# A change to a kernel

A Trainium2 kernel in raw Bass. Each change is traced through the code before it is run; then its result is given, and at the end why.

## The inputs

From the reference program:

~~~python
kernel_name = 'mk_gnn_resnorm_d4_gnn_r64_7ea764'
~~~

The reference program's inputs, by name, type and shape:

~~~text
x: float32 [50000, 96]
src: int32 [25000]
dst: int32 [25000]
edge_attr_17: float32 [25000, 17]
L0_gnn_W1: float32 [96, 17]
L0_gnn_b1: float32 [96]
L0_gnn_W2: float32 [96, 96]
L0_gnn_b2: float32 [96]
L0_gnn_Ws: float32 [96, 96]
L0_gnn_bs: float32 [96]
L0_gnn_Wn: float32 [96, 96]
L0_gnn_bn: float32 [96]
L3_gnn_W1: float32 [96, 96]
L3_gnn_b1: float32 [96]
L3_gnn_W2: float32 [96, 96]
L3_gnn_b2: float32 [96]
L3_gnn_prelu_a: float32 [96]
~~~

## The kernel

This version passes the check below. Parts that the changes do not touch are left out, as marked.

~~~python
from contextlib import ExitStack
import concourse.bass as bass
import numpy as np
from concourse import mybir
fp32 = mybir.dt.float32
bf16 = mybir.dt.bfloat16
i32 = mybir.dt.int32
ALU = mybir.AluOpType
ACT = mybir.ActivationFunctionType
AXX = mybir.AxisListType.X
N, E, D, ED = 50000, 25000, 96, 17
P = 128
EP = P - 1
U = 8
H = U // 2
NI = -(-(-(-E // EP)) // U)
NT = NI * U
# ... lines 18 to 20 left out
REST = E - FULL * EP
PAD = 65000.0
BIG = 1 << 20
TROWS = P * NT
LO = 256
HP = 98
NODES = HP * 2 * LO
MAGIC = 12582912.0
MF = 8
F_IN, F_OUT, F_DEND, F_SSTART, F_L2, F_L1 = range(6)
R_KEY, R_COL, R_W, R_L1, R_TGT = range(5)
NP_ = 125
NJ = N // NP_
J = 8
NG = NJ // J
ZROWS = LO
# ... lines 37 to 40 left out
def hold(eng, sem, value, turns):
    eng.wait_ge(sem, value)
    eng.sem_inc(turns, 1)
class Signal:
    def __init__(self, sem, first):
        self.sem, self.at = sem, first
class Chain:
    def __init__(self, eng, sem):
        self.eng, self.sem, self.n = eng, sem, 0
# ... lines 50 to 53 left out
class Program:
    def __init__(self, nc, ctx, ins, out):
        self.nc, self.ctx, self.i, self.out = nc, ctx, ins, out
        self.turns = self.sem("turns_pool")
        self.turns_act = self.sem("turns_act")
        self.turns_dve = self.sem("turns_dve")
        self.turns_sp = self.sem("turns_sp")
# ... lines 61 to 63 left out
    def sem(self, name):
        return self.ctx.enter_context(self.nc.semaphore(name))
    def shared(self, name, dma=False, pool_dma=False):
        if name not in self.counters:
            self.counters[name] = Signal(self.sem(name), 0 if pool_dma else 16 if dma else 1)
            if not pool_dma:
                self.fresh.append(self.counters[name])
        return self.counters[name]
    def start(self, eng):
        for s in self.fresh:
            eng.sem_inc(s.sem, s.at)
        self.fresh = []
    def dram(self, name, shape, dt=fp32):
        return self.nc.dram_tensor(name, shape, dt).ap()
    def build(self):
        nc, ctx = self.nc, self.ctx
        def sb(name, shape, dt=fp32):
            return ctx.enter_context(nc.sbuf_tensor(name, shape, dt))
        self.bank = [ctx.enter_context(nc.psum_tensor(f"bank{b}", [P, 512], fp32)) for b in range(8)]
        self.ident = sb("ident", [P, P])
        self.src_i = sb("src_i", [P, NT], i32)
        self.dst_i = sb("dst_i", [P, NT], i32)
# ... lines 86 to 95 left out
        self.l1 = [sb(f"l1_{k}", [P, NT], i32) for k in range(2)]
# ... lines 97 to 99 left out
        self.brow_d = self.dram("brow_d", [NT, P])
        self.brow_s = self.dram("brow_s", [NT, P])
        self.srow = self.dram("srow", [NT, P])
        self.hrow = self.dram("hrow", [NT, P])
        self.meta = self.dram("meta", [NODES, MF])
        self.rec = self.dram("rec", [TROWS, MF])
        self.agg_d = self.dram("agg_d", [N, D])
        self.agg_s = self.dram("agg_s", [N, D])
        self.x1 = self.dram("x1", [N, D])
        self.tab1 = self.dram("tab1", [2 * TROWS + ZROWS, D])
        self.tab2 = self.dram("tab2", [2 * TROWS + N, D])
        self.xp = self.dram("xp", [P, NT * D])
        self.x3 = self.dram("x3", [N, D])
        self.z1 = self.dram("z1", [N, D])
# ... lines 114 to 151 stand in the diff
            self.passes("l3a", "plain", self.z1)
            self.dense("d3")
            self.passes("l3b", "plain", self.z2)
        self.dense("d4")
    def load_edges(self):
        nc, i = self.nc, self.i
        with ExitStack() as s:
            def tmp(name, shape, dt=fp32):
                return s.enter_context(nc.sbuf_tensor(name, shape, dt))
# ... lines 161 to 171 left out
            def _(pool):
                nc.gpsimd.memset(self.ident[:, :], 0.0).then_inc(identity, 1)
                pool.wait_ge(identity, 1)
                nc.gpsimd.affine_select(out=self.ident[:, :], in_=self.ident[:, :], compare_op=ALU.not_equal, fill=1.0,
                                        base=0, pattern=[[-1, P]], channel_multiplier=1).then_inc(identity, 1)
# ... lines 177 to 222 left out
            def _(pe):
                pe.wait_ge(identity, 2)
                pe.wait_ge(made, 1)
                for k in range(2):
                    for c in range(2):
                        nc.tensor.transpose(self.bank[2 * k + c][:, 0:CH], rowf[k][:, c, :],
                                            self.ident[0:CH, 0:CH]).then_inc(turned, 1)
# ... lines 230 to 232 left out
            def tmp(name, shape, dt=fp32):
                return s.enter_context(nc.sbuf_tensor(name, shape, dt))
# ... lines 235 to 261 left out
            def steps(eng, body):
                body(0, 0)
                with eng.Fori(0, (NI - 3) // 2) as k:
                    body(k * 2 + 1, 1)
                    body(k * 2 + 2, 0)
                body(NI - 2, 1)
                body(NI - 1, 0)
# ... lines 269 to 282 left out
                def body(n, b):
                    for u in range(U):
                        hold(pool, rounded.sem, rounded.at + n * U + (u + 1), self.turns)
                        if not (isinstance(n, int) and n * U + u < 2):
                            hold(pool, looked.sem, looked.at + n * U + (u - 1), self.turns)
                        nc.gpsimd.tensor_sub(fine[u % 2][:, :], snap[u % 2][:, :], coarse[u % 2][:, :]
                                             ).then_inc(split.sem, 1)
# ... lines 290 to 298 left out
                def body(n, b):
                    if not (isinstance(n, int) and n == 0):
                        sp.wait_ge(nears.sem, nears.at + n * U)
                        sp.sem_inc(self.turns_sp, 1)
                    if not (isinstance(n, int) and n == NI - 1):
                        load(n + 1, 1 - b)
# ... lines 305 to 424 left out
            def tmp(name, shape, dt=fp32):
                return s.enter_context(nc.sbuf_tensor(name, shape, dt))
# ... lines 427 to 450 left out
            def _(pe):
                for k in range(2):
                    pe.wait_ge(totals, k + 1)
                    nc.tensor.matmul(self.bank[2 + k][0:HP, 0:1], tri[:, :], cum[:, M - 1:M], start=True,
                                     stop=True).then_inc(offs, 1)
# ... lines 456 to 489 left out
            def _(sp):
                sp.wait_ge(made, 1)
                sp.dma_start(self.meta.rearrange("(p m) f -> p (m f)", p=HP),
                             record[:, :, :].rearrange("p m f -> p (m f)")).then_inc(stored, 16)
                sp.dma_start(self.dinv_n.rearrange("(p m) f -> p (m f)", p=HP), dinv[:, :]).then_inc(stored, 16)
                sp.wait_ge(stored, 32)
    def gather_rows(self, name, table, index, width, to, copy=None, clear=()):
# ... lines 497 to 537 left out
            def _(dve):
                if clear:
                    nc.vector.memset(zero[:, :], 0.0).then_inc(blank, 1)
                dve.sem_inc(moved.sem, 2)
                with dve.Fori(0, NI) as n:
                    for h in range(2):
                        for u in range(h * H, (h + 1) * H):
                            hold(dve, filled[u].sem, filled[u].at + n * 16 + 16, self.turns_dve)
                        nc.vector.tensor_copy(to[:, bass.ds((n * U + h * H) * width, H * width)],
                                              self.G[:, h * H * width:(h + 1) * H * width]).then_inc(moved.sem, 1)
            if copy is not None:
                @block.sync
                def _(sp):
                    sp.wait_ge(moved.sem, moved.at + 2 * NI + 2)
                    sp.dma_start(copy, to[:, :]).then_inc(stored.sem, 16)
                    sp.wait_ge(stored.sem, stored.at + 16)
        for u in range(U):
            filled[u].at += 16 * NI
        picked.at += 2 * NI
# ... lines 557 to 562 stand in the diff
            def tmp(name, shape, dt=fp32):
                return s.enter_context(nc.sbuf_tensor(name, shape, dt))
            valid, rank, a, b, c, edge = (tmp(n, [P, NT]) for n in ("valid", "rank", "wa", "wb", "wc", "edge"))
            record, blank = tmp("edge_record", [P, NT, MF]), tmp("blank_record", [P, NT, MF])
            row = tmp("record_row", [P, NT], i32)
            ring = tmp("record_ring", [P, U * MF])
            ms = self.ms[:, :].rearrange("p (t f) -> p t f", f=MF)
            md = self.md[:, :].rearrange("p (t f) -> p t f", f=MF)
# ... lines 571 to 576 left out
            def _(act):
                act.wait_ge(roots, 1)
                for x in (a, b, c):
                    nc.scalar.activation(x[:, :], x[:, :], ACT.Sqrt).then_inc(rooted, 1)
            @block.sync
            def _(sp):
# ... lines 583 to 588 stand in the diff
                link = Chain(dve, chain)
                link(v.memset(blank[:, :, :], 0.0))
# ... lines 591 to 642 left out
                with dve.Fori(1, NI) as n:
                    for h in range(2):
                        hold(dve, sent[h].sem, sent[h].at + n * 16 * H, self.turns_dve)
# ... lines 646 to 652 stand in the diff
                with pool.Fori(0, NI) as n:
                    for h in range(2):
# ... lines 655 to 658 left out
                        for u in range(h * H, (h + 1) * H):
                            nc.gpsimd.indirect_dma_start(
                                out=self.rec, out_offset=bass.IndirectOffsetOnAxis(ap=self.cur[:, u:u + 1], axis=0),
                                in_=ring[:, u * MF:(u + 1) * MF], in_offset=None, bounds_check=TROWS - 1,
# ... lines 663 to 669 stand in the diff
                return s.enter_context(nc.sbuf_tensor(name, shape, dt))
            got = tmp("records", [P, NT, MF])
            step = tmp("record_step", [P, NT])
            rowb = tmp("rowb_s", [CH, 2, P])
            landed, keyed, turned, made, stored, chain = (self.sem(f"order_{n}") for n in
# ... lines 675 to 680 stand in the diff
                sp.wait_ge(made, 1)
                sp.dma_start(self.brow_s.rearrange("(c p) q -> p c q", c=2), rowb[:, :, :]).then_inc(stored, 16)
                sp.wait_ge(stored, 16)
            @block.vector
            def _(dve):
# ... lines 686 to 703 left out
                dve.sem_inc(made, 1)
            @block.tensor
            def _(pe):
                pe.wait_ge(keyed, 1)
# ... lines 708 to 820 stand in the diff
        tables = {"power": self.tab1, "smooth": self.tab2}.get(mode)
        table_at = N if mode == "smooth" else 0
        first = {"mul": self.i["x"], "plain": table, "power": self.x1,
# ... lines 824 to 829 left out
        update, smooth = mode == "power", mode == "smooth"
# ... lines 831 to 834 left out
        landed = [self.shared(f"pass_landed{h}", True) for h in range(2)]
# ... lines 836 to 839 left out
        O, G = self.O, self.G
        U, H, NI = UP, UP // 2, NT // UP
        main, carry = self.bank[0:H], self.bank[H:H + 2]
        HD = H * D
# ... lines 844 to 852 left out
        def at_cols(start, size):
            return slice(start, start + size) if isinstance(start, int) else bass.ds(start, size)
        with ExitStack() as s:
            def tmp(n, shape, dt=fp32):
                return s.enter_context(nc.sbuf_tensor(f"{name}_{n}", shape, dt))
# ... lines 858 to 1095 left out
        gated.at += tiles * (mode == "mul")
        linked.at += 1 + 2 * smooth
        selfed.at += tiles * smooth
        for h in range(2):
            updated[h].at += K * NI * update
# ... lines 1101 to 1107 stand in the diff
        R4 = 4
        x2 = self.tab2[0:N, :]
        first = {"d0": i["x"], "d1": self.x1, "d2": x2, "d3": self.z1, "d4": self.z2}[kind]
        agg = self.agg_s if kind == "d1" else self.agg_d
        norm_to = {"d0": self.x1, "d1": x2, "d2": self.x3, "d4": self.out}.get(kind)
# ... lines 1113 to 1126 stand in the diff
        rows = lambda t: t.rearrange("(p j) d -> p (j d)", p=NP_)
        LMAX = 8
        def run(eng, parts):
            def turn(it, j):
# ... lines 1131 to 1142 left out
        with ExitStack() as s:
            def tmp(n, shape, dt=fp32):
                return s.enter_context(nc.sbuf_tensor(f"{kind}_{n}", shape, dt))
            X, A, Rr = tmp("X", [NP_, B * W]), tmp("A", [NP_, B * W]), tmp("R", [NP_, B * W])
            if normed:
                C, Q = tmp("C", [NP_, B * W]), tmp("Q", [NP_, B * W])
# ... lines 1149 to 1164 left out
            def v2(x, b):
                return x[:, b * W:(b + 1) * W]
            def v3(x, b):
                return v2(x, b).rearrange("p (j d) -> p j d", d=D)
# ... lines 1169 to 1172 left out
            def data(sg, g, b, m=1):
                return sg.at + (g - b) * (16 // B) * m + 16 * m
            def before(sg, g, b, m=1):
                return sg.at + (g - b) * (16 // B) * m
            if True:
                def load(g, b):
                    eng = nc.sync
                    hold(eng, read.sem, read.at + g + 1, self.turns_sp)
# ... lines 1181 to 1188 stand in the diff
                    cols = bass.ds(g * W, W) if not isinstance(g, int) else slice(g * W, (g + 1) * W)
                    eng.dma_start(rows(norm_to)[:, cols], v2(C, b)).then_inc(stored[b].sem, 16)
                def store_z(g, b):
                    eng = nc.sync
                    hold(eng, kept.sem, kept.at + g * 2 + 2 + 4, self.turns_sp)
                    cols = bass.ds(g * W, W) if not isinstance(g, int) else slice(g * W, (g + 1) * W)
# ... lines 1195 to 1197 left out
            def _(sp):
                n = 0
                with nc.allow_non_contiguous_dma(reason="weights are transposed once"):
# ... lines 1201 to 1213 left out
                    if conv:
                        weight(dinv[:, :], self.dinv_n[0:N, :].rearrange("(p j) a -> p (j a)", p=NP_))
                        weight(bias[:, :], i["c1" if kind == "d3" else "c2"].partition_broadcast(NP_))
# ... lines 1217 to 1224 stand in the diff
                for b in range(B):
                    groups = len(range(b, NG, B))
                    if normed:
                        sp.wait_ge(stored[b].sem, stored[b].at + 16 * groups)
                    if product_to is not None:
                        sp.wait_ge(zstored[b].sem, zstored[b].at + 16 * groups)
            mm_from = {"d0": 2, "d2": 7, "d3": 4}.get(kind)
            @block.tensor
            def _(pe):
# ... lines 1234 to 1238 left out
                def turn(g, b):
                    if kind == "d0":
                        pe.wait_ge(landed[b].sem, data(landed[b], g, b, 2))
                        sources = (X, A)
                    elif kind == "d2":
                        pe.wait_ge(divided.sem, divided.at + g + 1 + B)
                        sources = (C,)
                    else:
                        pe.wait_ge(active.sem, active.at + g + 1)
# ... lines 1248 to 1255 stand in the diff
                                                           src[:, c0:c0 + D], self.ident[0:NP_, 0:NP_])
                            last.then_inc(turned.sem, 1)
# ... lines 1258 to 1270 stand in the diff
                            if kind == "d0":
                                nc.tensor.matmul(o, xt[:, r:r + NP_], wa[:, :], start=True, stop=False)
                                last = nc.tensor.matmul(o, at_[:, r:r + NP_], wb[:, :], start=False, stop=True)
# ... lines 1274 to 1289 stand in the diff
                                                 ).then_inc(copied.sem, 1)
                            k += 1
                def square(g, b):
# ... lines 1293 to 1295 left out
                def root(g, b):
# ... lines 1297 to 1303 left out
                def keep(g, b):
                    b2 = b % 2
                    act.wait_ge(product.sem, product.at + g + 1 + 2)
                    act.wait_ge(zstored[b].sem, before(zstored[b], g, b))
                    for half in range(2):
# ... lines 1309 to 1319 stand in the diff
                    parts.append((mm_from, copy))
# ... lines 1321 to 1326 stand in the diff
                if kind == "d0":
                    nc.vector.memset(xt[D:D + 2, :], 1.0).then_inc(const.sem, 1)
                else:
                    dve.sem_inc(const.sem, 1)
                dve.sem_inc(read.sem, B)
                dve.sem_inc(spread.sem, B)
# ... lines 1333 to 1339 stand in the diff
                        done[0] += 1
                        ins.then_inc(inner.sem, 1)
                        dve.wait_ge(inner.sem, inner.at + g * steps + done[0])
# ... lines 1343 to 1355 left out
                    elif kind == "d1":
                        dve.wait_ge(scaled.sem, scaled.at + g + 1)
                        link(v.scalar_tensor_tensor(out=v2(Rr, b), in0=v2(X, b), scalar=1.0 + 0.1 / THETA,
                                                    in1=v2(A, b), op0=ALU.mult, op1=ALU.add))
                    elif kind == "d2":
# ... lines 1361 to 1383 stand in the diff
                def variance(g, b):
                    dve.wait_ge(squared.sem, squared.at + g + 1)
                    dve.wait_ge(rooted.sem, rooted.at + g + 1)
                    nc.vector.tensor_reduce(out=var[:, b * J:(b + 1) * J], in_=v3(Q, b), axis=AXX, op=ALU.add
                                            ).then_inc(spread.sem, 1)
                def invert(g, b):
# ... lines 1390 to 1408 stand in the diff
                        hold(pool, copied.sem, copied.at + g * 2 + 2, self.turns)
                    pool.wait_ge(summed.sem, summed.at + g + 1)
                    nc.gpsimd.tensor_tensor(out=v3(C, b), in0=v3(Rr, b), in1=per_row(mean, b), op=ALU.add
                                            ).then_inc(centred.sem, 1)
                def divide(g, b):
# ... lines 1414 to 1420 stand in the diff
        n_src = 2 if kind == "d0" else 1
# ... lines 1422 to 1428 stand in the diff
        copied.at += 2 * B + (2 * n_src * NG if mm_from is not None else 0)
        kept.at += 4 + 2 * NG * (product_to is not None)
        for sg in (summed, squared):
            sg.at += NG * normed
        for sg in (centred, divided):
            sg.at += (NG + B) * normed
        if mm_from is not None:
# ... lines 1436 to 1446 stand in the diff
    ins = dict(x=x, src=src, dst=dst, ea=edge_attr_17, W1=W1, b1=b1, W2=W2, b2=b2, Ws=Ws, bs=bs, Wn=Wn, bn=bn,
               V1=V1, c1=c1, V2=V2, c2=c2, prelu_a=prelu_a)
# ... lines 1449 to 1453 left out
def kernel(**inputs):
# ... lines 1455 to 1460 left out
    for name in _INS:
        a = _np.ascontiguousarray(inputs[name])
        arrays[f"in_{name}_dram"] = a
        args.append(nc.dram_tensor(f"in_{name}_dram", a.shape, _mybir.dt.from_np(a.dtype), kind="ExternalInput").ap())
    for i, (shape, dtype) in enumerate(_OUTS):
        dt = _mybir.dt.from_np(_np.dtype(dtype))
        args.append(nc.dram_tensor(f"out_{i}_dram", shape, dt, kind="ExternalOutput").ap())
# ... lines 1468 to 1470 left out
~~~

## The check

Each version is built for the chip and then run in the instruction-level simulator with its race detector on. The run must end, and the outputs must be finite and agree with the reference within bounds. A version can fail by a data race, a semaphore race, a deadlock, NaN or inf, wrong values, a read of memory that it has not written, or a refusal by the build. The simulator fills memory that was never written with NaN and refuses most reads of bytes that still belong to an earlier tile. The race detector takes semaphore waits and drains, with what follows from them, as order. Queue order serves between TensorE's matmuls and transposes, except in the row-tile case below; on another engine it does not order a compute instruction's write after an earlier compute instruction's read, whatever the distance. It also counts as data races, when nothing orders them, two engines on one PSUM bank and 32-partition quadrant, reads included; two matmuls from different row tiles of one tiling mode into one bank and quadrant; and two Pool instructions in which different Q7 cores both read or both write the same 16 partitions, the cores being counted from each operand's start partition. A wait on an engine's compute instruction covers its earlier compute instructions. Most reads of SBUF or PSUM bytes last written under another tensor's name are refused, padding included.

## Change 1, to the kernel above

~~~diff
--- before.py
+++ after.py
@@ -114,38 +114,33 @@
         self.z2 = self.dram("z2", [N, D])
         self.dinv_n = self.dram("dinv_n", [NODES, 1])
         with ExitStack() as s:
-            def tmp(name, shape, dt=fp32):
-                return s.enter_context(nc.sbuf_tensor(name, shape, dt))
-            self.src_f = tmp("src_f", [P, NT])
-            self.load_edges()
-            self.cnt = tmp("cnt", [P, NT])
-            self.ms = tmp("ms", [P, NT * MF])
-            self.md = tmp("md", [P, NT * MF])
-            self.count_edges()
-            self.gather_rows("ms", self.meta, self.src_i, MF, self.ms, clear=(
-                (self.agg_d, NP_), (self.agg_s, NP_), (self.tab1[2 * TROWS:2 * TROWS + ZROWS, :], P)))
-            self.gather_rows("md", self.meta, self.dst_i, MF, self.md, clear=(
-                (self.tab1[TROWS:2 * TROWS, :], P), (self.tab2[N:N + 2 * TROWS, :], P)))
-            self.edge_records()
-        self.load_records()
+            self.T = s.enter_context(nc.sbuf_tensor("T0", [P, NT * D], fp32))
+            with ExitStack() as s2:
+                def tmp(name, shape, dt=fp32):
+                    return s2.enter_context(nc.sbuf_tensor(name, shape, dt))
+                self.src_f = tmp("src_f", [P, NT])
+                self.load_edges()
+                self.cnt = tmp("cnt", [P, NT])
+                self.ms = tmp("ms", [P, NT * MF])
+                self.md = tmp("md", [P, NT * MF])
+                self.count_edges()
+                self.gather_rows("ms", self.meta, self.src_i, MF, self.ms, clear=(
+                    (self.agg_d, NP_), (self.agg_s, NP_), (self.tab1[2 * TROWS:2 * TROWS + ZROWS, :], P)))
+                self.gather_rows("md", self.meta, self.dst_i, MF, self.md, clear=(
+                    (self.tab1[TROWS:2 * TROWS, :], P), (self.tab2[N:N + 2 * TROWS, :], P)))
+                self.edge_records()
+            self.rows = s.enter_context(nc.sbuf_tensor("rows_l0", [P, NT * P], fp32))
+            self.load_records(self.brow_d)
+            self.passes("l0", "mul")
         with ExitStack() as s:
-            self.rows = s.enter_context(nc.sbuf_tensor("rows_l0", [P, NT * P], fp32))
-            self.T = s.enter_context(nc.sbuf_tensor("T0", [P, NT * D], fp32))
-            self.load_keys(self.brow_d)
-            self.edge_mlp()
-            self.passes("l0", "mul")
-        self.dense("d0")
-        with ExitStack() as s:
-            self.rows = s.enter_context(nc.sbuf_tensor("rows_l1", [P, NT * P], fp32))
-            self.T = s.enter_context(nc.sbuf_tensor("T1", [P, NT * D], fp32))
-            self.load_keys(self.brow_s)
-            self.passes("l1", "power")
-        self.dense("d1")
-        with ExitStack() as s:
-            self.rows = s.enter_context(nc.sbuf_tensor("rows_l2", [P, NT * P], fp32))
+            self.rows = s.enter_context(nc.sbuf_tensor("rows", [P, NT * P], fp32))
+            self.dense("d0", self.brow_s)
+            with ExitStack() as s2:
+                self.T = s2.enter_context(nc.sbuf_tensor("T1", [P, NT * D], fp32))
+                self.passes("l1", "power")
+            self.dense("d1", self.brow_d)
             with ExitStack() as s2:
                 self.T = s2.enter_context(nc.sbuf_tensor("T2", [P, NT * D], fp32))
-                self.load_keys(self.brow_d)
                 self.gather_rows("t2", self.tab2, self.dst_i, D, self.T, self.xp)
                 self.passes("l2", "smooth")
             self.dense("d2")
@@ -557,6 +552,100 @@
         moved.at += 2 * NI + 2
         stored.at += 16 * (copy is not None)
         cleared.at += 16 * clears
+    def edge_mlp(self, s, block):
+        nc, i = self.nc, self.i
+        def tmp(name, shape, dt=fp32):
+            return s.enter_context(nc.sbuf_tensor(name, shape, dt))
+        def at_cols(start, size):
+            return slice(start, start + size) if isinstance(start, int) else bass.ds(start, size)
+        C = ED + 1
+        w1 = tmp("w1a", [C, D])
+        w2 = tmp("w2a", [D + 1, D])
+        ea = tmp("ea", [P, 2, U * C])
+        eat = tmp("eat", [C, U * P])
+        hid = tmp("hid", [D + 1, U * P])
+        weights, blank, in0, in1 = (self.sem(f"mlp_{n}") for n in ("weights", "blank", "in0", "in1"))
+        turned, copied, hidden, rect, product, kept = (
+            self.shared(f"mlp_{n}") for n in ("turned", "copied", "hidden", "rect", "product", "kept"))
+        landed = (in0, in1)
+        of = i["ea"]
+        def steps(eng, body):
+            with eng.Fori(0, NI // 2) as k:
+                body(k * 2, 0)
+                body(k * 2 + 1, 1)
+            body(NI - 1, 0)
+        @block.sync
+        def _(sp):
+            self.start(sp)
+            with nc.allow_non_contiguous_dma(reason="weights are transposed once"):
+                sp.dma_start(w1[0:ED, :], i["W1"].rearrange("c k -> k c")).then_inc(weights, 16)
+                sp.dma_start(w1[ED:C, :], i["b1"].rearrange("(a c) -> a c", a=1)).then_inc(weights, 16)
+                sp.dma_start(w2[0:D, :], i["W2"].rearrange("c k -> k c")).then_inc(weights, 16)
+                sp.dma_start(w2[D:D + 1, :], i["b2"].rearrange("(a c) -> a c", a=1)).then_inc(weights, 16)
+                sp.wait_ge(blank, 2)
+                def body(n, b):
+                    v = ea[:, b, :].rearrange("p (t c) -> p t c", c=C)
+                    sp.wait_ge(turned.sem, turned.at + n * 2 + 2)
+                    if isinstance(n, int):
+                        first = n * U * EP
+                        full = (E - first) // EP
+                        sp.dma_start(v[1:P, 0:full, 0:ED], of[first:first + full * EP, :].rearrange(
+                            "(t q) c -> q t c", q=EP)).then_inc(landed[b], 16)
+                        sp.dma_start(v[1:REST + 1, full:full + 1, 0:ED], of[first + full * EP:E, :].rearrange(
+                            "(t q) c -> q t c", t=1)).then_inc(landed[b], 16)
+                    else:
+                        sp.dma_start(v[1:P, :, 0:ED], of[bass.ds(n * (U * EP), U * EP), :].rearrange(
+                            "(t q) c -> q t c", q=EP)).then_inc(landed[b], 16)
+                steps(sp, body)
+        @block.vector
+        def _(dve):
+            for b in range(2):
+                nc.vector.memset(ea[:, b, :], 1.0).then_inc(blank, 1)
+            nc.vector.memset(hid[D:D + 1, :], 1.0).then_inc(blank, 1)
+        @block.tensor
+        def _(pe):
+            pe.sem_inc(turned.sem, 4)
+            pe.wait_ge(weights, 64)
+            pe.wait_ge(blank, 3)
+            def body(n, b):
+                pe.wait_ge(landed[b], 16 * (n // 2 + 2) if isinstance(n, int) else (n - b) * 8 + 16)
+                for k in range(2):
+                    pe.wait_ge(copied.sem, copied.at + n * 2)
+                    for u in range(k * H, (k + 1) * H):
+                        last = nc.tensor.transpose(self.bank[k][0:C, (u - k * H) * P:(u - k * H + 1) * P],
+                                                   ea[:, b, u * C:(u + 1) * C], self.ident[:, :])
+                    last.then_inc(turned.sem, 1)
+                for k in range(2):
+                    pe.wait_ge(copied.sem, copied.at + n * 2 + k + 1)
+                    pe.wait_ge(rect.sem, rect.at + n * 2)
+                    nc.tensor.matmul(self.bank[2 + k][0:D, :], w1[:, :], eat[:, k * H * P:(k + 1) * H * P],
+                                     start=True, stop=True).then_inc(hidden.sem, 1)
+                for k in range(2):
+                    pe.wait_ge(rect.sem, rect.at + n * 2 + k + 1)
+                    pe.wait_ge(kept.sem, kept.at + n * 2)
+                    for u in range(k * H, (k + 1) * H):
+                        last = nc.tensor.matmul(self.bank[4 + k][:, (u - k * H) * D:(u - k * H + 1) * D],
+                                                hid[:, u * P:(u + 1) * P], w2[:, :], start=True, stop=True)
+                    last.then_inc(product.sem, 1)
+            steps(pe, body)
+        @block.scalar
+        def _(act):
+            def body(n, b):
+                for k in range(2):
+                    act.wait_ge(turned.sem, turned.at + n * 2 + k + 5)
+                    act.wait_ge(hidden.sem, hidden.at + n * 2)
+                    nc.scalar.activation(eat[:, k * H * P:(k + 1) * H * P], self.bank[k][0:C, :],
+                                         ACT.Copy).then_inc(copied.sem, 1)
+                for k in range(2):
+                    act.wait_ge(hidden.sem, hidden.at + n * 2 + k + 1)
+                    act.wait_ge(product.sem, product.at + n * 2)
+                    nc.scalar.activation(hid[0:D, k * H * P:(k + 1) * H * P], self.bank[2 + k][0:D, :],
+                                         ACT.Relu).then_inc(rect.sem, 1)
+                for k in range(2):
+                    hold(act, product.sem, product.at + n * 2 + k + 1, self.turns_act)
+                    nc.scalar.activation(self.T[:, at_cols((n * U + k * H) * D, H * D)],
+                                         self.bank[4 + k][:, 0:H * D], ACT.Copy).then_inc(kept.sem, 1)
+            steps(act, body)
     def edge_records(self):
         nc = self.nc
         with ExitStack() as s:
@@ -583,6 +672,7 @@
                 sp.wait_ge(blanked, 1)
                 sp.dma_start(self.rec.rearrange("(p t) f -> p (t f)", p=P),
                              blank[:, :, :].rearrange("p t f -> p (t f)")).then_inc(stored, 16)
+            self.edge_mlp(s, block)
             @block.vector
             def _(dve):
                 v = nc.vector
@@ -646,7 +736,6 @@
                         fill_ring(n, h)
             @block.gpsimd
             def _(pool):
-                self.start(pool)
                 nc.gpsimd.iota(edge[:, :], pattern=[[EP, NT]], base=-1, channel_multiplier=1,
                                allow_small_or_imprecise_dtypes=True).then_inc(const, 1)
                 pool.wait_ge(stored, 16)
@@ -663,7 +752,7 @@
                                 oob_is_err=False).then_inc(sent[h].sem, 16)
                 for h in range(2):
                     pool.wait_ge(sent[h].sem, sent[h].at + 16 * H * NI)
-    def load_records(self):
+    def load_records(self, brow):
         nc = self.nc
         with ExitStack() as s:
             def tmp(name, shape, dt=fp32):
@@ -675,6 +764,11 @@
                                                           ("landed", "keyed", "turned", "made", "stored", "chain"))
             tiles = bass.AP(self.rec.tensor, 0, [[MF, P], [EP * MF, NT], [1, MF]])
             block = s.enter_context(nc.Block())
+            @block.scalar
+            def _(act):
+                keys_there = self.load_keys(act, brow)
+                self.start(act)
+                act.wait_ge(*keys_there)
             @block.sync
             def _(sp):
                 sp.dma_start(got[:, :, :], tiles).then_inc(landed, 16)
@@ -708,113 +802,12 @@
                 for c in range(2):
                     nc.tensor.transpose(self.bank[c][0:CH, 0:P], self.key_s[:, c * CH:(c + 1) * CH],
                                         self.ident[:, :]).then_inc(turned, 1)
-    def load_keys(self, brow):
-        nc = self.nc
-        landed = self.shared("keys_landed", True)
-        with nc.Block() as block:
-            @block.sync
-            def _(sp):
-                self.start(sp)
-                sp.dma_start(self.rows[:, :], brow.rearrange("t q -> (t q)").partition_broadcast(P)
-                             ).then_inc(landed.sem, 16)
-                sp.wait_ge(landed.sem, landed.at + 16)
-        landed.at += 16
-    def edge_mlp(self):
-        nc, i = self.nc, self.i
-        with ExitStack() as s:
-            def tmp(name, shape, dt=fp32):
-                return s.enter_context(nc.sbuf_tensor(name, shape, dt))
-            C = ED + 1
-            w1 = tmp("w1a", [C, D])
-            w2 = tmp("w2a", [D + 1, D])
-            ea = tmp("ea", [P, 2, U * C])
-            eat = tmp("eat", [C, U * P])
-            hid = tmp("hid", [D + 1, U * P])
-            weights, blank, in0, in1 = (self.sem(f"mlp_{n}") for n in ("weights", "blank", "in0", "in1"))
-            turned, copied, hidden, rect, product, kept = (
-                self.shared(f"mlp_{n}") for n in ("turned", "copied", "hidden", "rect", "product", "kept"))
-            landed = (in0, in1)
-            of = i["ea"]
-            block = s.enter_context(nc.Block())
-            def steps(eng, body):
-                with eng.Fori(0, NI // 2) as k:
-                    body(k * 2, 0)
-                    body(k * 2 + 1, 1)
-                body(NI - 1, 0)
-            @block.sync
-            def _(sp):
-                self.start(sp)
-                with nc.allow_non_contiguous_dma(reason="weights are transposed once"):
-                    sp.dma_start(w1[0:ED, :], i["W1"].rearrange("c k -> k c")).then_inc(weights, 16)
-                    sp.dma_start(w1[ED:C, :], i["b1"].rearrange("(a c) -> a c", a=1)).then_inc(weights, 16)
-                    sp.dma_start(w2[0:D, :], i["W2"].rearrange("c k -> k c")).then_inc(weights, 16)
-                    sp.dma_start(w2[D:D + 1, :], i["b2"].rearrange("(a c) -> a c", a=1)).then_inc(weights, 16)
-                    sp.wait_ge(blank, 2)
-                    def body(n, b):
-                        v = ea[:, b, :].rearrange("p (t c) -> p t c", c=C)
-                        sp.wait_ge(turned.sem, turned.at + n * 2 + 2)
-                        if isinstance(n, int):
-                            first = n * U * EP
-                            full = (E - first) // EP
-                            sp.dma_start(v[1:P, 0:full, 0:ED], of[first:first + full * EP, :].rearrange(
-                                "(t q) c -> q t c", q=EP)).then_inc(landed[b], 16)
-                            sp.dma_start(v[1:REST + 1, full:full + 1, 0:ED], of[first + full * EP:E, :].rearrange(
-                                "(t q) c -> q t c", t=1)).then_inc(landed[b], 16)
-                        else:
-                            sp.dma_start(v[1:P, :, 0:ED], of[bass.ds(n * (U * EP), U * EP), :].rearrange(
-                                "(t q) c -> q t c", q=EP)).then_inc(landed[b], 16)
-                    steps(sp, body)
-            @block.vector
-            def _(dve):
-                for b in range(2):
-                    nc.vector.memset(ea[:, b, :], 1.0).then_inc(blank, 1)
-                nc.vector.memset(hid[D:D + 1, :], 1.0).then_inc(blank, 1)
-                def body(n, b):
-                    for k in range(2):
-                        dve.wait_ge(product.sem, product.at + n * 2 + k + 1)
-                        nc.vector.tensor_copy(self.T[:, bass.ds((n * U + k * H) * D, H * D)],
-                                              self.bank[4 + k][:, 0:H * D]).then_inc(kept.sem, 1)
-                steps(dve, body)
-            @block.tensor
-            def _(pe):
-                pe.sem_inc(turned.sem, 4)
-                pe.wait_ge(weights, 64)
-                pe.wait_ge(blank, 3)
-                def body(n, b):
-                    pe.wait_ge(landed[b], 16 * (n // 2 + 2) if isinstance(n, int) else (n - b) * 8 + 16)
-                    for k in range(2):
-                        pe.wait_ge(copied.sem, copied.at + n * 2)
-                        for u in range(k * H, (k + 1) * H):
-                            last = nc.tensor.transpose(self.bank[k][0:C, (u - k * H) * P:(u - k * H + 1) * P],
-                                                       ea[:, b, u * C:(u + 1) * C], self.ident[:, :])
-                        last.then_inc(turned.sem, 1)
-                    for k in range(2):
-                        pe.wait_ge(copied.sem, copied.at + n * 2 + k + 1)
-                        pe.wait_ge(rect.sem, rect.at + n * 2)
-                        nc.tensor.matmul(self.bank[2 + k][0:D, :], w1[:, :], eat[:, k * H * P:(k + 1) * H * P],
-                                         start=True, stop=True).then_inc(hidden.sem, 1)
-                    for k in range(2):
-                        pe.wait_ge(rect.sem, rect.at + n * 2 + k + 1)
-                        pe.wait_ge(kept.sem, kept.at + n * 2)
-                        for u in range(k * H, (k + 1) * H):
-                            last = nc.tensor.matmul(self.bank[4 + k][:, (u - k * H) * D:(u - k * H + 1) * D],
-                                                    hid[:, u * P:(u + 1) * P], w2[:, :], start=True, stop=True)
-                        last.then_inc(product.sem, 1)
-                steps(pe, body)
-            @block.scalar
-            def _(act):
-                def body(n, b):
-                    for k in range(2):
-                        act.wait_ge(turned.sem, turned.at + n * 2 + k + 5)
-                        act.wait_ge(hidden.sem, hidden.at + n * 2)
-                        nc.scalar.activation(eat[:, k * H * P:(k + 1) * H * P], self.bank[k][0:C, :],
-                                             ACT.Copy).then_inc(copied.sem, 1)
-                    for k in range(2):
-                        act.wait_ge(hidden.sem, hidden.at + n * 2 + k + 1)
-                        act.wait_ge(product.sem, product.at + n * 2)
-                        nc.scalar.activation(hid[0:D, k * H * P:(k + 1) * H * P], self.bank[2 + k][0:D, :],
-                                             ACT.Relu).then_inc(rect.sem, 1)
-                steps(act, body)
+    def load_keys(self, eng, brow):
+        keys = self.shared("keys_landed", True)
+        eng.dma_start(self.rows[:, :], brow.rearrange("t q -> (t q)").partition_broadcast(P)
+                      ).then_inc(keys.sem, 16)
+        keys.at += 16
+        return keys.sem, keys.at
     def passes(self, name, mode, table=None):
         nc = self.nc
         K = {"mul": 1, "plain": 1, "power": K1, "smooth": K2}[mode]
@@ -1101,7 +1094,7 @@
             stored[h].at += (K - 1) * 16 * NI
             sent[h].at += 16 * H * NI
             landed[h].at += K * NI * 16 * (mode == "smooth")
-    def dense(self, kind):
+    def dense(self, kind, brow=None):
         nc, i = self.nc, self.i
         W = J * D
         B = 4
@@ -1113,14 +1106,16 @@
         product_to = {"d2": self.z1, "d3": self.z2}.get(kind)
         normed = norm_to is not None
         conv = kind in ("d3", "d4")
-        loads = 3 if kind == "d4" else 2
+        loads = 2
         names = ("read", "turned", "copied", "product", "summed", "centred", "squared", "spread", "rooted", "inverted", "divided",
-                 "shifted", "scaled", "active", "kept", "inner")
+                 "shifted", "scaled", "active", "kept", "inner", "averaged", "added", "totalled")
         sig = {n: self.shared(f"dense_{n}") for n in names}
-        read, turned, copied, product, summed, centred, squared, spread, rooted, inverted, divided, shifted, scaled, active, kept, inner = (
+        read, turned, copied, product, summed, centred, squared, spread, rooted, inverted, divided, shifted, scaled, active, kept, inner, averaged, added, totalled = (
             sig[n] for n in names)
         landed = [self.shared(f"dense_landed{b}", True) for b in range(B)]
         stored = [self.shared(f"dense_stored{b}", True) for b in range(B)]
+        x3_there = [self.shared(f"dense_x3_{b}", True) for b in range(B)]
+        late = 2 if kind == "d4" else 0
         zstored = [self.shared(f"dense_zstored{b}", True) for b in range(B)]
         wts = self.shared("dense_weights", True)
         const = self.shared("dense_const")
@@ -1181,8 +1176,10 @@
                     cols = bass.ds(g * W, W) if not isinstance(g, int) else slice(g * W, (g + 1) * W)
                     eng.dma_start(v2(X, b), rows(first)[:, cols]).then_inc(landed[b].sem, 16)
                     eng.dma_start(v2(A, b), rows(agg)[:, cols]).then_inc(landed[b].sem, 16)
-                    if kind == "d4":
-                        eng.dma_start(v2(X3, b), rows(self.x3)[:, cols]).then_inc(landed[b].sem, 16)
+                def load_x3(g, b):
+                    hold(nc.sync, added.sem, added.at + g + 1, self.turns_sp)
+                    cols = bass.ds(g * W, W) if not isinstance(g, int) else slice(g * W, (g + 1) * W)
+                    nc.sync.dma_start(v2(X3, b), rows(self.x3)[:, cols]).then_inc(x3_there[b].sem, 16)
                 def store(g, b):
                     eng = nc.sync
                     hold(eng, divided.sem, divided.at + g + 1 + B, self.turns_sp)
@@ -1217,8 +1214,10 @@
                         weight(slope[:, :], i["prelu_a"].partition_broadcast(NP_))
                 assert n == n_w
                 parts = [(0, load)]
+                if kind == "d4":
+                    parts.append((1, load_x3))
                 if normed:
-                    parts.append((6, store))
+                    parts.append((6 + late, store))
                 if product_to is not None:
                     parts.append((8 if kind == "d2" else 5, store_z))
                 run(sp, parts)
@@ -1248,8 +1247,8 @@
                         sources = (Rr,)
                     pe.wait_ge(copied.sem, copied.at + g * 2 * len(sources) + 2 * B)
                     k = 0
-                    for src in sources:
-                        for half in range(2):
+                    for half in range(2):
+                        for src in sources:
                             for j in range(R4):
                                 c0 = b * W + (half * R4 + j) * D
                                 last = nc.tensor.transpose(self.bank[k][0:D, j * NP_:(j + 1) * NP_],
@@ -1258,13 +1257,13 @@
                             k += 1
                 def mult(g, b):
                     n_src = 2 if kind == "d0" else 1
-                    pe.wait_ge(copied.sem, copied.at + g * 2 * n_src + 2 * n_src + 2 * B)
                     if kind == "d0":
                         pe.wait_ge(read.sem, read.at + g + B - 1)
                     else:
                         pe.wait_ge(kept.sem, kept.at + g * 2 + 2)
                     b2 = b % 2
                     for half in range(2):
+                        pe.wait_ge(copied.sem, copied.at + (g * 2 + half + 1) * n_src + 2 * B)
                         for j in range(R4):
                             r = (b2 * J + half * R4 + j) * NP_
                             o = self.bank[4 + b2 * 2 + half][0:NP_, j * D:(j + 1) * D]
@@ -1274,16 +1273,18 @@
                             else:
                                 last = nc.tensor.matmul(o, xt[:, r:r + NP_], wa[:, :], start=True, stop=True)
                     last.then_inc(product.sem, 1)
-                run(pe, [(mm_from + 1, mult), (mm_from, turn)])
+                run(pe, [(mm_from, turn), (mm_from, mult)])
             @block.scalar
             def _(act):
+                if brow is not None:
+                    keys_there = self.load_keys(act, brow)
                 def copy(g, b):
                     b2 = b % 2
                     act.wait_ge(product.sem, product.at + g + 1)
                     k = 0
                     n_src = 2 if kind == "d0" else 1
-                    for to in ((xt, at_) if kind == "d0" else (xt,)):
-                        for half in range(2):
+                    for half in range(2):
+                        for to in ((xt, at_) if kind == "d0" else (xt,)):
                             act.wait_ge(turned.sem, turned.at + g * 2 * n_src + k + 1)
                             c0 = (b2 * J + half * R4) * NP_
                             nc.scalar.activation(to[0:D, c0:c0 + R4 * NP_], self.bank[k][0:D, 0:R4 * NP_], ACT.Copy
@@ -1309,11 +1310,22 @@
                         c0 = b * W + half * R4 * D
                         nc.scalar.activation(Z[:, c0:c0 + R4 * D], self.bank[4 + b2 * 2 + half][0:NP_, 0:R4 * D],
                                              ACT.Copy).then_inc(kept.sem, 1)
+                def average(g, b):
+                    hold(act, landed[b].sem, data(landed[b], g, b, loads), self.turns_act)
+                    for j in range(J):
+                        c0 = b * W + j * D
+                        col = bass.ds(g * J + j, 1) if not isinstance(g, int) else slice(g * J + j, g * J + j + 1)
+                        last = nc.scalar.activation(X[:, c0:c0 + D], X[:, c0:c0 + D], ACT.Copy, scale=dinv[:, col])
+                    last.then_inc(averaged.sem, 1)
+                if kind == "d4":
+                    act.wait_ge(wts.sem, wts.at + 16 * n_w)
                 act.wait_ge(const.sem, const.at + 2)
                 act.sem_inc(copied.sem, 2 * B)
                 act.sem_inc(kept.sem, 4)
                 act.sem_inc(rooted.sem, B)
-                parts = [(5, root), (4, square)] if normed else []
+                parts = [(5 + late, root), (4 + late, square)] if normed else []
+                if kind == "d4":
+                    parts.append((2, average))
                 if product_to is not None:
                     parts.append((mm_from + 1, keep))
                 if mm_from is not None:
@@ -1321,6 +1333,8 @@
                 if kind == "d1":
                     parts.append((2, scale_agg))
                 run(act, parts)
+                if brow is not None:
+                    act.wait_ge(*keys_there)
             @block.vector
             def _(dve):
                 nc.vector.memset(eps[:, :], 1e-5).then_inc(const.sem, 1)
@@ -1333,7 +1347,7 @@
                 dve.sem_inc(inverted.sem, B)
                 if conv:
                     dve.wait_ge(wts.sem, wts.at + 16 * n_w)
-                steps = {"d0": 3, "d1": 2, "d2": 2, "d3": 3, "d4": 6}[kind]
+                steps = {"d0": 3, "d1": 2, "d2": 2, "d3": 2, "d4": 2}[kind]
                 def residual(g, b):
                     done = [0]
                     def link(ins):
@@ -1361,23 +1375,27 @@
                         link(v.scalar_tensor_tensor(out=v2(Rr, b), in0=v2(X, b), scalar=2.0, in1=v2(A, b),
                                                     op0=ALU.mult, op1=ALU.add))
                     else:
-                        cols = bass.ds(g * J, J) if not isinstance(g, int) else slice(g * J, (g + 1) * J)
-                        link(v.tensor_tensor(out=v3(Rr, b), in0=v3(X, b),
-                                             in1=dinv[:, cols].unsqueeze(2).to_broadcast([NP_, J, D]), op=ALU.mult))
                         dve.wait_ge(shifted.sem, shifted.at + g + 1)
-                        link(v.tensor_add(v2(Rr, b), v2(Rr, b), v2(A, b)))
+                        dve.wait_ge(averaged.sem, averaged.at + g + 1)
+                        link(v.tensor_add(v2(Rr, b), v2(X, b), v2(A, b)))
                         link(v.scalar_tensor_tensor(out=v3(A, b), in0=v3(Rr, b), scalar=0.0, in1=per_feature(slope),
                                                     op0=ALU.min, op1=ALU.mult))
                         last = v.scalar_tensor_tensor(out=v2(Rr, b), in0=v2(Rr, b), scalar=0.0, in1=v2(A, b),
                                                       op0=ALU.max, op1=ALU.add)
-                        if kind == "d3":
-                            last.then_inc(active.sem, 1)
-                            dve.wait_ge(active.sem, active.at + g + 1)
-                            dve.sem_inc(read.sem, 1)
-                            return
-                        link(last)
-                        link(v.tensor_add(v2(Rr, b), v2(Rr, b), v2(X3, b)))
+                        last.then_inc(active.sem, 1)
+                        dve.wait_ge(active.sem, active.at + g + 1)
+                        dve.sem_inc(read.sem, 1)
+                        return
                     dve.sem_inc(read.sem, 1)
+                    average_of(g, b, link)
+                def x3_added(g, b):
+                    def link(ins):
+                        ins.then_inc(totalled.sem, 1)
+                        dve.wait_ge(totalled.sem, totalled.at + g + 1)
+                    dve.wait_ge(added.sem, added.at + g + 1 + B)
+                    average_of(g, b, link)
+                def average_of(g, b, link):
+                    v = nc.vector
                     link(v.tensor_reduce(out=mean[:, b * J:(b + 1) * J], in_=v3(Rr, b), axis=AXX, op=ALU.add))
                     v.tensor_single_scalar(mean[:, b * J:(b + 1) * J], mean[:, b * J:(b + 1) * J], -1.0 / D,
                                            op=ALU.mult).then_inc(summed.sem, 1)
@@ -1390,19 +1408,35 @@
                     dve.wait_ge(rooted.sem, rooted.at + g + 1 + B)
                     dve.wait_ge(divided.sem, divided.at + g + 1)
                     nc.vector.reciprocal(inv[:, b * J:(b + 1) * J], std[:, b * J:(b + 1) * J]).then_inc(inverted.sem, 1)
-                run(dve, ([(6, invert), (5, variance)] if normed else []) + [(3, residual)])
+                parts = [(6 + late, invert), (5 + late, variance)] if normed else []
+                if kind == "d4":
+                    parts.append((5, x3_added))
+                run(dve, parts + [(3, residual)])
             @block.gpsimd
             def _(pool):
                 self.start(pool)
                 if normed:
                     pool.sem_inc(centred.sem, B)
                     pool.sem_inc(divided.sem, B)
+                if kind == "d4":
+                    pool.sem_inc(added.sem, B)
                 if conv:
                     pool.wait_ge(wts.sem, wts.at + 16 * n_w)
                 def shift(g, b):
                     pool.wait_ge(landed[b].sem, data(landed[b], g, b, loads))
                     nc.gpsimd.tensor_tensor(out=v3(A, b), in0=v3(A, b), in1=per_feature(bias), op=ALU.add
                                             ).then_inc(shifted.sem, 1)
+                def average(g, b):
+                    hold(pool, landed[b].sem, data(landed[b], g, b, loads), self.turns)
+                    cols = bass.ds(g * J, J) if not isinstance(g, int) else slice(g * J, (g + 1) * J)
+                    nc.gpsimd.tensor_tensor(out=v3(X, b), in0=v3(X, b),
+                                            in1=dinv[:, cols].unsqueeze(2).to_broadcast([NP_, J, D]), op=ALU.mult
+                                            ).then_inc(averaged.sem, 1)
+                def add_x3(g, b):
+                    pool.wait_ge(active.sem, active.at + g + 1)
+                    hold(pool, x3_there[b].sem, data(x3_there[b], g, b), self.turns)
+                    nc.gpsimd.tensor_tensor(out=v2(Rr, b), in0=v2(Rr, b), in1=v2(X3, b), op=ALU.add
+                                            ).then_inc(added.sem, 1)
                 def centre(g, b):
                     hold(pool, stored[b].sem, before(stored[b], g, b), self.turns)
                     if kind == "d2":
@@ -1414,7 +1448,11 @@
                     pool.wait_ge(inverted.sem, inverted.at + g + 1 + B)
                     nc.gpsimd.tensor_tensor(out=v3(C, b), in0=v3(C, b), in1=per_row(inv, b), op=ALU.mult
                                             ).then_inc(divided.sem, 1)
-                parts = [(6, divide), (4, centre)] if normed else []
+                parts = [(6 + late, divide), (4 + late, centre)] if normed else []
+                if kind == "d4":
+                    parts.append((4, add_x3))
+                if kind == "d3":
+                    parts.append((2, average))
                 if conv:
                     parts.append((2, shift))
                 run(pool, parts)
@@ -1422,7 +1460,8 @@
         read.at += NG + B
         const.at += 2
         wts.at += 16 * n_w
-        inner.at += NG * {"d0": 3, "d1": 2, "d2": 2, "d3": 3, "d4": 6}[kind]
+        inner.at += NG * {"d0": 3, "d1": 2, "d2": 2, "d3": 2, "d4": 2}[kind]
+        totalled.at += NG * (kind == "d4")
         spread.at += B + NG * normed
         rooted.at += B + NG * normed
         inverted.at += B + NG * normed
@@ -1436,11 +1475,14 @@
             turned.at += 2 * n_src * NG
             product.at += NG + 2
         shifted.at += NG * conv
-        active.at += NG * (kind == "d3")
+        active.at += NG * conv
+        averaged.at += NG * conv
+        added.at += (NG + B) * (kind == "d4")
         scaled.at += NG * (kind == "d1")
         for b in range(B):
             groups = 16 * len(range(b, NG, B))
             landed[b].at += groups * loads
+            x3_there[b].at += groups * (kind == "d4")
             stored[b].at += groups * normed
             zstored[b].at += groups * (product_to is not None)
 def build_program(nc, x, src, dst, edge_attr_17, W1, b1, W2, b2, Ws, bs, Wn, bn, V1, c1, V2, c2, prelu_a, out):
~~~

### Trace

1. The diff in order.
 - `build`: T0 now spans record building and `l0`; one `rows` tensor spans d0 to `l3b`.
 - `edge_mlp` takes a block and joins `edge_records`; its PSUM evacuation of banks 4 and 5 into T moves from Vector to Scalar.
 - `edge_records` loses `self.start(pool)`.
 - `load_records` and `dense` load `rows` on the Scalar queue through `load_keys`, semaphore `keys_landed`.
 - `dense`: transposes go half by half; `mult` shares the lag of `turn`; new signals `averaged`, `added`, `totalled`, `x3_there`; d4 lags grow by `late`=2; the dinv product leaves Vector.

2. Sizes: NI=25, NT=200, NG=50. T takes 200*96*4=76800 B and rows 102400 B. `l0` holds both, as before. `load_records` adds got 6400, step 800, rowb 1024, under the roughly 10 KiB that `edge_mlp` added beside both before. d0 beside rows: X, A, R, C, Q at 12288 B are 61440, and two turned buffers about 16000. d2 already stood beside rows with Z as a sixth such buffer. The zero tile of `gather_rows`, now beside T0, is on left-out lines; that total cannot be formed.

3. Which keys does each pass find? `load_records(self.brow_d)` serves l0; d0 loads brow_s for l1; d1 loads brow_d for l2, l3a and l3b. brow_s is stored under `sp.wait_ge(stored, 16)` in `load_records`, before d0. In d1 the load overwrites rows after l1 has ended. `keys.at` starts at 16: the first wait is 32 (start 16 plus DMA 16), then 48, then 64. Act ends each block on that wait, so rows are complete before a reader.

4. Can the merged block deadlock? Act first does `wait_ge(roots, 1)` and the Sqrts, then the MLP. Vector runs three memsets, then the record work that raises roots. SP waits `blanked`, which Vector raises after the memsets, stores the blank records, then runs the MLP loads. PE waits weights 64 and blank 3. No engine waits backwards. Whether one block takes two functions per engine is not shown; the placement relies on program order.

5. MLP counts. n=0: PE adds 4 to turned at base 1; SP needs 3, Act needs 6 and 7. The transposes raise it to 6 and 7. `kept` base 1: PE at n=0 needs 1, at n=1 needs 3, after Act's two copies. At n=24, `at_cols` gives columns 18432 and 18816, the last ending at 19200, so T is written whole. Bank 4 or 5 is written only after `kept`, read only after `product`. An ACTIVATE may read PSUM and write SBUF, so the moved copy is legal.

6. Does the removed pool start leave a signal unset? `self.start(sp)` runs inside `edge_mlp`, traced after `edge_records` has set up, and empties `fresh`. A new question: is Pool's ring wait now satisfied partly by an increment from SP, with nothing printed ordering SP's start before Pool's wait? If so, and if one signal counted both halves, two Vector increments could replace SP's one. With one per half, the refill waits `sent[h]`, which closes it. The lines of Pool's wait are left out; the suspicion stays conditional.

7. d0 transposes: k=0..3 are X half 0, A half 0, X half 1, A half 1 into banks 0..3. `copy` walks halves then (xt, at_), the same order. `mult` needs (g*2+half+1)*2+2B=8: for g=0, 10 then 12, with base 8 from `sem_inc`. Half 0 thus has both sources; half 1 has all four. For g=49, 206 and 208, the end count. While PE computes half 0, Act writes the other columns from other banks.

8. Does `turn` then `mult` of the same g hang? `copy(g)` needs product g+1 with 2 preset, so only `mult(g-2)`. In d2 and d3, `keep(g-1)` precedes `copy(g)` and needs `mult(g-1)`, from PE's previous turn. `mult(g)` needs kept g*2+2 with 4 preset, so `keep(g-2)`. No cycle. In d0, read at g+B-1 gives residual g-2, which freed banks 4+b2*2.

9. d3: `average` on Pool waits landed, writes X, raises averaged; Vector waits shifted and averaged before the add. X and A are reloaded only after `read`. Both tensors and dinv are SBUF, legal for Pool, and `wts` is waited. Links are two, matching steps=2.

10. d4: Act scales X with `scale=dinv[:, col]`, a [125,1] SBUF operand; the Trainium skill says a scale may be a per-partition pointer operand. It waits `wts` and landed. eight calls, the last raises averaged. Whether the builder takes a register column there is unseen.

11. d4's Rr: residual raises active; Pool waits it and x3_there, adds X3, raises added; Vector waits added.at+g+1+B, preset B. g=0 needs 5, g=49 needs 54, all delivered. The link on totalled runs once per g, ending at NG. X3 reload for g=4 needs added.at+5, so add 0. Mean is rewritten after Vector's residual path; its Rr reuse wait against `centre` lies on left-out lines and its count did not change.

12. d4 turn order: load(it) needs residual it-4 (Vector lag 3); x3_added(it-5) needs add_x3 (lag 4) and load_x3 (lag 1); centre lag 6, variance 7, root 7, invert 8, divide 8, store 8. Each producer precedes its consumer in lag or shares its lag: invert(it-8) needs root of the turn before. Lag 8 equals LMAX. No cycle. Ends: landed by groups*2, x3_there by groups, averaged and active by NG*conv, added by NG+B. All agree.

13. The counts, lags and buffers printed all close. What is left is conditional: the start increment's order, two functions per engine, and the zero tile beside T0. The riskiest new access is Pool's in-place add into Rr, closed by `pool.wait_ge(active.sem, active.at + g + 1)` and `dve.wait_ge(added.sem, added.at + g + 1 + B)`. The forecast is a pass, with a semaphore race as the leading alternative.

Verdict before the run: it passes the check (chance of passing: 69 in 100).

### Result

The version failed with a data race.

~~~text
RaceCondition: Single-core race (core 0)
READ(rows_l0) without proper synchronization with prior op WRITE(rows_l0) that updates keys_landed to 16, but this READ only waited on keys_landed >= 0. The prior op is SDMA packets on HWDGE queue of Activation (qActDynamicHW) engines 0,1,2,3,4,5,6,7,8,9,10,11,12,13,14,15 (#57 on engine 0).
Prior Instruction I-3263 : ACT DMACopy out=[dt.float32@rows_l0_set:[[25600, 128], [12800, 2], [1, 12800]]] in=[dt.float32@brow_d_set:[[0, 128], [12800, 2], [1, 12800]]] queue=qActDynamicHW mode=Copy oob_is_err=True cce_op=AluOpType.bypass single_packet=False ant_dge_precooked=True  update:S[keys_landed]+=16
Current Instruction I-3916 : DVE TensorScalarPtr wait:S[pass_multiplied]>=2 out=[dt.float32@l0_S_set:[[1280, 128], [1, 128]]] in=[dt.float32@rows_l0_set:[[25600, 128], [1, 128]], dt.float32@key_d_set:[[200, 128], [1, 1]], dt.float32@ones_d_set:[[200, 128], [1, 1]]] op0=AluOpType.is_equal reverse0=False op1=AluOpType.mult reverse1=False apply_transpose=False is_tensor_scalar_addr=False is_scalar_tensor_tensor=False is_tensor_tensor_scan=False negate_second_output=False 
~~~

## Trying a fix

The prior op is the Act load of `rows_l0` from brow_d; the reader is Vector's is_equal in `l0`, with 0 as its known bound on keys_landed. `load_records` calls `self.load_keys(act, brow)` before `self.start(act)`. The DMA therefore owns the step 0 to 16, and Act's own `sem_inc` of 16 owns the step to 32. The final wait for 32 is likely taken as met by that Act increment, which follows the DMA's issue but not its landing, so the block's end hands Vector no order. The change set this off: the removed `load_keys` called `self.start(sp)` first, making its DMA the step from 16 to 32. The signal must be registered and started before the DMA. `dense` needs no edit: keys_landed is already at 32 in d0 and 48 in d1.

~~~diff
--- before.py
+++ after.py
@@ -767,6 +767,7 @@
             @block.scalar
             def _(act):
+                self.shared("keys_landed", True)
+                self.start(act)
                 keys_there = self.load_keys(act, brow)
-                self.start(act)
                 act.wait_ge(*keys_there)
             @block.sync
~~~

Registering first lets `self.start(act)` raise keys_landed to 16; the DMA then brings 32, exactly the final wait, so the landing is ordered before the block ends. No awaited count or buffer changes and no new wait is added. The remaining risk is that the order of the start increment is not the whole cause, or that later `dense` blocks, above all d4's new Pool and Act stages, hold a fault not yet reached. A pass is somewhat likelier than not. Chance of passing: 64 in 100.

The patched version passed the check.

The pass confirms the order of registering, starting and loading; the patched version was not run on a chip. It cures the fault and gives up no overlap. The try misstates a number: "Act's own `sem_inc` of 16" adds 32, because `load_keys` has already advanced `at`.

## Why change 1 failed

`start` emits `eng.sem_inc(s.sem, s.at)` with `at` as it stands at that moment. `self.shared("keys_landed", True)` makes the signal with `at` = 16, but `load_keys` also runs `keys.at += 16` before it returns. Called first, it leaves 32 for `start` to add where 16 was meant.

That increment alone meets Act's wait for 32, with nothing landed, and with the DMA the semaphore reaches 48. No wait implies the DMA's own step. The surplus of 16 would stay: d0 waits for 48 and d1 for 64, each already reached by the earlier load (not run).

Before the change, `load_keys` called `self.start(sp)` ahead of the DMA and of `landed.at += 16`, so the wait needed the DMA's 16. A chip would be exposed too: the Trainium skill's DMA page says landed data is known only from the full completion increment, so the pass could read stale bytes.

The trace in hindsight. Step 3 went wrong. It wrote "the first wait is 32 (start 16 plus DMA 16)", taking the 16 from the signal's first value and not from the moment `start` executes. The claim in that step that rows are complete before a reader falls with it, and so does step 13's "The counts, lags and buffers printed all close". The trace did not compare the order of start and load with the one in the removed `load_keys`.

Step 6 came close, since it looked at `self.start(sp)` emptying `fresh`, but asked only which engine increments and whether it does so before Pool's wait, not by how much. Its conditional suspicion about Pool's ring wait, and the question in step 4 about two functions per engine, concern lines that the patched version keeps, and it passed the check. The counts in steps 5 and 7 hold, 7's being relative to `copied.at`.

To carry over. Where a change moves a helper that both registers a counter and advances it, evaluate at trace time the value that the start-up increment reads, and check that the wait cannot be met without the DMA's own 16.
